# A change to a kernel

A Trainium2 kernel in Tile. Each change is traced through the code before it is run; then its result is given, and at the end why.

## The inputs

The reference program's inputs, by name, type and shape:

~~~text
x: float32 [16, 1024, 256]
adj: int32 [16, 1024, 1024]
L0_gnn_W: float32 [4, 256, 64]
L0_gnn_a_src: float32 [4, 5, 64]
L0_gnn_a_dst: float32 [4, 5, 64]
L0_gnn_bias: float32 [4, 64]
L0_gnn_ln_gamma: float32 [4, 64]
L0_gnn_ln_beta: float32 [4, 64]
L1_gnn_gamma1: float32 [256]
L1_gnn_beta1: float32 [256]
L1_gnn_gamma2: float32 [256]
L1_gnn_beta2: float32 [256]
L1_gnn_W1: float32 [256, 1024]
L1_gnn_b1: float32 [1024]
L1_gnn_W2: float32 [1024, 256]
L1_gnn_b2: float32 [256]
~~~

## The kernel

This version passes the check below. Parts that the changes do not touch are left out, as marked.

~~~python
import math
from contextlib import ExitStack
import concourse.bass as bass
import concourse.tile as tile
from concourse import mybir
from concourse._compat import with_exitstack
from concourse.masks import make_identity
F32 = mybir.dt.float32
BF16 = mybir.dt.bfloat16
I32 = mybir.dt.int32
U8 = mybir.dt.uint8
AF = mybir.ActivationFunctionType
OP = mybir.AluOpType
PSUM = bass.MemoryType.PSUM
P = 128
NEG0 = -1e9
NEG1 = -1e30
EPS_HEAD = 1e-6
# ... lines 19 to 24 stand in the diff
    tc: tile.TileContext,
    x: bass.AP,
    adj: bass.AP,
    w0: bass.AP,
    a_src: bass.AP,
    a_dst: bass.AP,
    bias0: bass.AP,
    lng0: bass.AP,
    lnb0: bass.AP,
    gamma1: bass.AP,
    beta1: bass.AP,
    gamma2: bass.AP,
    beta2: bass.AP,
    w1: bass.AP,
    b1: bass.AP,
    w2: bass.AP,
    b2: bass.AP,
# ... lines 42 to 48 stand in the diff
    DFF = w1.shape[1]
    H1 = 8
    HD = D // H1
    NB = N // P
    DC = D // P
    FC = DFF // P
    HALF = 512
    NH = N // HALF
    BPH = HALF // P
    Q = 32
    TILE = 64
    PAIR = 2
    GB = 2
    QUAD = 4
    NEAR0 = math.sqrt(0.5 - 2.0**-10)
    NEAR1 = math.sqrt(0.5 + 2.0**-10)
# ... lines 65 to 83 stand in the diff
    nc.vector.memset(spread, 0.0)
    for h in range(H0):
        nc.vector.memset(spread[h * Q : h * Q + 1, :], 1.0)
    unit = const.tile([P, Q], F32, name="unit")
    nc.vector.memset(unit, 0.0)
# ... lines 89 to 101 left out
    apart = [const.tile([P, H0, Q], F32, name=f"apart{g}") for g in range(GB)]
    for t in apart:
        nc.vector.memset(t, 0.0)
    terms = ((a_src, nc.sync, w0e[:, :, D + H0 : D + 2 * H0]), (a_dst, nc.scalar, w0e[:, :, D : D + H0]))
    at = one.tile([P, 3, PAIR, HO, T], F32, name="v0")
    vectors = [at[:, i, :, :, :] for i in range(3)] + [one.tile([P, PAIR, HO, T], F32, name="xl")]
    for i, (src, queue, _) in enumerate(terms):
        for pair in range(H0 // PAIR):
            queue.dma_start(
                vectors[i * PAIR + pair].rearrange("p h e t -> p (h e t)"),
                bass.AP(
# ... lines 113 to 117 left out
    def rows(queue, src, name):
        t = const.tile([P, D], F32, name=name)
        queue.dma_start(t, bass.AP(tensor=src.tensor, offset=src.offset, ap=[[0, P], [1, D]]))
        return t
    bias0_r = rows(nc.scalar, bias0, "bias0_r")
    for i, (_, _, dst) in enumerate(terms):
        for c in range(DC):
            t = two.tile([P, H0, HO], F32, name="z")
            for pair in range(H0 // PAIR):
                heads = slice(pair * PAIR, (pair + 1) * PAIR)
                nc.vector.tensor_mul(
                    t[:, heads, :],
# ... lines 130 to 132 left out
            nc.vector.tensor_reduce(dst[:, c, :], t, axis=mybir.AxisListType.X, op=OP.add)
    lng0_r, lnb0_r, b2_r = [
        const.tile([P, D], F32, name=name) for name in ("lng0_r", "lnb0_r", "b2_r")
    ]
    g1_c, be1_c, g2_c, be2_c = [const.tile([P, DC], F32, name=name) for name in ("g1_c", "be1_c", "g2_c", "be2_c")]
# ... lines 138 to 153 stand in the diff
                nc.tensor.matmul(
                    pb[:, f : f + 1],
                    w1_sb[:, c, f * P : (f + 1) * P],
                    be2_c[:, c : c + 1],
# ... lines 158 to 164 stand in the diff
    def power(src, n, name):
        r = small.tile([P, n], F32, name=name)
        nc.gpsimd.tensor_tensor(r, src, mhalf[:, :n], op=OP.pow)
        return r
    def statistics(src, mv):
        st = small.tile([P, 6], F32, name="st")
        nc.vector.bn_stats(st, src)
        nc.vector.bn_aggr(mv, st)
    def minus_mean(mean, r, n):
        t = small.tile([P, n], F32, name=f"t{n}")
        nc.vector.scalar_tensor_tensor(t, mean, -1.0, r, op0=OP.mult, op1=OP.mult)
        return t
    def scale_shift(dst, src, t, r, n):
        for g in range(n):
            nc.scalar.activation(dst[:, g, :], src[:, g, :], AF.Identity, bias=t[:, g : g + 1], scale=r[:, g : g + 1])
    banks0 = [{"busy": False, "readers": [], "taken": i} for i in range(2)]
    def bank0(shape, dtype=F32):
        i = min((i for i in range(2) if not banks0[i]["busy"]), key=lambda i: banks0[i]["taken"])
# ... lines 183 to 189 stand in the diff
        return ps_s.tile(shape, F32, name="ps")
    def transpose_rows(dst, src, scale=None, shift=None):
        pt = side_bank([P, DC, GB, P])
        for g in range(GB):
            for c in range(DC):
                nc.tensor.transpose(pt[:, c, g, :], src[:, g, c * P : (c + 1) * P], ident)
        pt = pt.rearrange("p c g q -> p c (g q)")
        if scale is None:
            nc.scalar.copy(dst, pt)
        else:
            for c in range(DC):
# ... lines 201 to 224 stand in the diff
        nc.sync.dma_start(t, x[b, k * P : (k + count) * P, :].rearrange("(g p) d -> p g d", p=P))
    adj_blocks = {}
    x_blocks = {}
    def load_adj(i):
        b, k = divmod(i, NB)
        if b < B:
            ak = adj_blocks[i] = three.tile([P, N], BF16, name="ak")
            nc.gpsimd.dma_start(ak, adj[b, k * P : (k + 1) * P, :])
    def load_blocks(i):
        b, k = divmod(i, NB // GB)
        if b < B:
            xk = x_blocks[i] = two.tile([P, GB, D], F32, name="xk")
            load_x(xk, b, k * GB, GB)
    def prepare(b, hb, esr, v0, dinv, mask):
        def turn_mask(k):
            i = b * NB + k
            ak = adj_blocks.pop(i)
            pt, _ = bank0([P, NB, P], BF16)
            for j in range(NB):
                nc.tensor.transpose(pt[:, j, :], ak[:, j * P : (j + 1) * P], identb)
            nc.scalar.activation(
                mask[k // BPH][:, :, k % BPH * P : (k % BPH + 1) * P],
                pt,
                AF.Square,
                bias=shift_c,
                scale=-(NEAR0 + NEAR1),
                accum_out=types[:, i : i + 1],
            )
            load_adj(i + 3)
        for k in range(0, NB, GB):
            i = b * (NB // GB) + k // GB
            load_blocks(i + 1)
# ... lines 257 to 265 stand in the diff
            for g in range(GB):
                ph, bank = bank0([P, D + 2 * H0])
                for c in range(DC):
                    nc.tensor.matmul(ph, xT[:, c, g * P : (g + 1) * P], w0e[:, c, :], start=c == 0, stop=c == DC - 1)
                nc.scalar.copy(apart[g][:, :, 0], ph[:, D + H0 : D + 2 * H0])
# ... lines 271 to 284 stand in the diff
        for g in range(GB):
            nc.tensor.transpose(es[:, g, :], apart[g].rearrange("p h q -> p (h q)"), ident)
        nc.scalar.copy(dst, es.rearrange("p g q -> p (g q)"))
        yield from ()
    def values0(v, ph):
        t = two.tile([P, H0, HO], F32, name="z")
        nc.vector.tensor_add(t.rearrange("p h e -> p (h e)"), ph[:, 0:D], bias0_r)
        nc.vector.tensor_mul(v[:, :, 0:HO], t, v[:, :, HO : HO + 1].to_broadcast([P, H0, HO]))
        yield from ()
    def attention0(b, hb, v0, esr, dinv, factors, mask, rinv):
        groups = [(n, pair) for n in range(NH) for pair in range(H0 // PAIR)]
        steps = [(n, hd, j4) for n in range(NH) for hd in range(H0) for j4 in range(0, NB, 4)]
        def spread_factor(n, pair):
            cb = two.tile([P, PAIR, HALF], F32, name="cb")
            pbs = [ps_s.tile([P, HALF], F32, name="ps") for _ in range(PAIR)]
            for e in range(PAIR):
                q = slice((pair * PAIR + e) * Q, (pair * PAIR + e + 1) * Q)
                nc.tensor.matmul(pbs[e], spread[q, :], esr[q, n * HALF : (n + 1) * HALF], start=True, stop=True)
            for e in range(PAIR):
                nc.scalar.activation(cb[:, e, :], pbs[e], AF.Exp, scale=0.99)
            return cb
        def weights(n, hd, j4):
            ps = []
            cb = cbs[n, hd // PAIR]
            for j2 in (j4, j4 + 2):
                p = four.tile([P, 2, HALF], F32, name="p0")
# ... lines 311 to 319 left out
                ps.append(p)
            return ps
        def products(ps, hd, j4, av):
            for i in range(4):
                for q in range(BPH):
                    for at in range(0, P, TILE):
                        nc.tensor.matmul(
                            av[at : at + TILE, q, :],
                            ps[i // 2][:, i % 2, q * P + at : q * P + at + TILE],
                            v0[:, j4 + i, hd, :],
                            start=j4 + i == 0 and q == 0,
# ... lines 331 to 340 stand in the diff
                bank["busy"] = True
            products(ps, hd, j4, av)
            if i + 1 < len(steps):
                ps = weights(*steps[i + 1])
            if j4 == 0 and i + 3 < len(steps) and hd % PAIR == PAIR - 1:
                g = steps[i + 3][0], steps[i + 3][1] // PAIR
                cbs[g] = spread_factor(*g)
            if j4 == NB - 4:
                t = two.tile([P, BPH, HO], F32, name="relu")
                relu = divide0(av, t, rinv[:, n * BPH : (n + 1) * BPH, hd])
# ... lines 351 to 362 stand in the diff
        complete(relu)
        h = o[:, :, hd * HO : (hd + 1) * HO]
        nc.vector.tensor_add(h, h, t)
        if hd % PAIR < PAIR - 1:
            return
        for first in range(hd):
            complete(norms[b, n, first])
        rowwise = [P, BPH, D]
        heads = slice((hd - PAIR + 1) * HO, (hd + 1) * HO)
        oh = o[:, :, heads].rearrange("p g (h e) -> p g h e", e=HO)
        per_head = [P, BPH, PAIR, HO]
        s = small.tile([P, BPH, PAIR], F32, name="s0")
        nc.vector.tensor_reduce(s, oh, axis=mybir.AxisListType.X, op=OP.add)
# ... lines 376 to 388 stand in the diff
        )
        nc.vector.tensor_scalar(v, v, 1.0 / HO, EPS_HEAD, op0=OP.mult, op1=OP.add)
        r = power(v.rearrange("p g e -> p (g e)"), BPH * PAIR, "r0").rearrange("p (g e) -> p g e", e=PAIR)
        pair = o[:, :, heads]
# ... lines 393 to 404 stand in the diff
        v2 = small.tile([P, 2, BPH], F32, name="v2")
# ... lines 406 to 427 stand in the diff
            pt = side_bank([P, GB, DC, P])
            for i in range(GB):
                for c in range(DC):
                    nc.tensor.transpose(pt[:, i, c, :], nT[:, c, (g + i) * P : (g + i + 1) * P], ident)
# ... lines 432 to 438 stand in the diff
        def exponentials(n, quad, jb):
            keys = slice(jb % BPH * P, (jb % BPH + 1) * P)
            of_keys, of_queries = half(jb // BPH)[2], half(n)[2]
            tiles = [ps_s.tile([P, HALF], F32, name="ps") for _ in range(QUAD)]
            for e in range(QUAD):
                q = slice(e * HD, (e + 1) * HD)
                nc.tensor.matmul(tiles[e], of_keys[q, quad, keys], of_queries[q, quad, :], start=True, stop=True)
            ps = []
            for e in range(0, QUAD, PAIR):
                p = six.tile([P, PAIR, HALF], F32, name="p")
                for i in range(PAIR):
                    nc.scalar.activation(p[:, i, :], tiles[e + i], AF.Exp, scale=SCALE1)
                ps.append(p)
            return ps
        def masked(n, quad, jb, ps):
            for p in ps:
                nc.vector.tensor_mul(p, p, mask[n][:, jb, None, :].to_broadcast([P, PAIR, HALF]))
        def products(quad, jb, ps, moved, held):
            values = half(jb // BPH)[1][:, jb % BPH, :, :]
            for e in range(PAIR):
                hd = quad * QUAD + e
                for at, v in ((e, values[:, hd, 0:HD]), (PAIR + e, unit)):
                    nc.tensor.matmul(
                        moved[at * Q : (at + 1) * Q, :], v, ps[0][:, e, :], start=jb == 0, stop=jb == NB - 1
                    )
            for e in range(PAIR):
                hd = quad * QUAD + PAIR + e
                for q in range(BPH):
                    for at in range(0, P, Q):
                        nc.tensor.matmul(
                            held[at : at + Q, q, e, :],
                            ps[1][:, e, q * P + at : q * P + at + Q],
                            values[:, hd, :],
                            start=jb == 0 and e == 0 and q == 0,
                            stop=jb == NB - 1 and e == PAIR - 1 and q == BPH - 1,
# ... lines 474 to 486 stand in the diff
                moved = ps_o.tile([P, HALF], F32, name="po")
                held = ps_o.tile([P, BPH, PAIR, HD + 1], F32, name="po")
            products(quad, jb, ready.pop(i - LAG), moved, held)
            if jb == NB - 1:
# ... lines 491 to 500 stand in the diff
        of_heads = o.rearrange("p k (h e) -> p k h e", e=HD)
        rinv = rinv[:, n * BPH : (n + 1) * BPH, :]
        def divide(first, sums, src):
            heads = slice(quad * QUAD + first, quad * QUAD + first + PAIR)
            nc.vector.reciprocal(rinv[:, :, heads], sums)
# ... lines 506 to 520 stand in the diff
        rowwise = [P, BPH, D]
        nc.vector.tensor_add(o, o, x1)
        mv = small.tile([P, BPH, 2], F32, name="mv1")
        for g in range(BPH):
            statistics(o[:, g, :], mv[:, g, :])
        v = small.tile([P, BPH], F32, name="v1s")
# ... lines 527 to 539 stand in the diff
        yield from ()
    def in_range(values):
        for op, bound in ((OP.max, LOW), (OP.min, HIGH)):
            seen = small.tile([P, NR], F32, name="seen")
            nc.vector.scalar_tensor_tensor(seen, values, bound, values, op0=op, op1=OP.is_equal)
            nc.vector.tensor_tensor(okr, okr, seen, op=OP.min)
    def mlp(b, halves):
        chunks = [(n, q) for n in range(NH) for q in range(0, BPH, GB)]
        def first(yT, q, f, hid):
            ph = ps_s.tile([P, GB * P], F32, name="ps")
            for c in range(DC):
                nc.tensor.matmul(
                    ph,
                    w1_sb[:, c, f * P : (f + 1) * P],
                    yT[:, c, q * P : (q + GB) * P],
# ... lines 555 to 557 left out
            nc.scalar.activation(hid[f // 4][:, f % 4, :], ph, AF.Gelu, bias=b1_sb[:, f : f + 1], scale=1.0)
        def second(n, q, g, hid, x1):
            k = n * BPH + q + g
            complete(halves[n][3])
            po = ps_o.tile([P, D], F32, name="po")
            for f in range(FC):
                nc.tensor.matmul(
                    po,
                    hid[f // 4][:, f % 4, g * P : (g + 1) * P],
                    w2_sb[:, f, :],
                    start=f == 0,
# ... lines 569 to 576 stand in the diff
            x1, yT = halves[n][:2]
            hid = []
            for f in range(FC):
                if f % 4 == 0:
# ... lines 581 to 594 stand in the diff
        mv = small.tile([P, 2], F32, name="mv")
        statistics(z[:, 0, :], mv)
# ... lines 597 to 605 stand in the diff
    norms = {}
    def finish_norms(b, n):
        for chain in [c for at, c in norms.items() if at[:2] == (b, n)]:
            complete(chain)
    place = [[0, 0.0], [0, 0.0]]
    def layer0():
        for b in range(B):
            place[0][:] = b, 0.0
            seen = three.tile([P, NR], F32, name="ranges")
            rinv1 = seen[:, 0 : NB * H1].rearrange("p (k h) -> p k h", h=H1)
            rinv0 = seen[:, NB * H1 : NB * (H1 + H0)].rearrange("p (k h) -> p k h", h=H0)
            factors = seen[:, NB * (H1 + H0) : NR].rearrange("p (k h) -> p k h", h=H0)
            hb = []
            esr = one.tile([P, N], F32, name="esr")
            dinv = two.tile([P, NB, H0], F32, name="dinv")
            v0 = one.tile([P, NB, H0, HO + 1], F32, name="v0")
            mask = [two.tile([P, NB, HALF], U8, name=f"mask{n}") for n in range(NH)]
            yield from prepare(b, hb, esr, v0, dinv, mask)
            handed[b] = seen, rinv1, mask
            yield from attention0(b, hb, v0, esr, dinv, factors, mask, rinv0)
        place[0][:] = B, 0.0
    def layer1():
        for b in range(B):
            place[1][:] = b, 0.0
            seen, rinv1, mask = handed.pop(b)
            def half(n):
                finish_norms(b, n)
                return handed[b, n]
            yT = [two.tile([P, DC, HALF], F32, name="yT") for _ in range(NH)]
            halves = {}
            def done(n, o, heads):
                x1 = handed[b, n][0]
# ... lines 638 to 645 stand in the diff
            in_range(seen)
# ... lines 647 to 652 stand in the diff
        for (start, low), (end, high) in zip(COURSE, COURSE[1:]):
            if done < end:
                return b + low + (high - low) * (done - start) / (end - start)
        return b + COURSE[-1][1]
    for i in range(3):
# ... lines 658 to 674 stand in the diff
    nc.vector.tensor_scalar(right, types, N / 2 + 2.0, None, op0=OP.is_lt)
    nc.vector.tensor_reduce(ok, right, axis=mybir.AxisListType.X, op=OP.min)
    least = const.tile([P, 1], F32, name="least_r")
    nc.vector.tensor_reduce(least, okr, axis=mybir.AxisListType.X, op=OP.min)
    nc.vector.tensor_tensor(ok, ok, least, op=OP.min)
@with_exitstack
def general_path(
    ctx: ExitStack,
    tc: tile.TileContext,
    x: bass.AP,
    adj: bass.AP,
    w0: bass.AP,
    a_src: bass.AP,
    a_dst: bass.AP,
    bias0: bass.AP,
    lng0: bass.AP,
    lnb0: bass.AP,
    gamma1: bass.AP,
    beta1: bass.AP,
    gamma2: bass.AP,
    beta2: bass.AP,
    w1: bass.AP,
    b1: bass.AP,
    w2: bass.AP,
    b2: bass.AP,
    out: bass.AP,
):
    nc = tc.nc
    B, N, D = x.shape
    H0, _, HO = w0.shape
    T = a_src.shape[2]
    DFF = w1.shape[1]
    H1 = 8
    HD = D // H1
    NB = N // P
    DC = D // P
    FC = DFF // P
    HALF = 512
    NH = N // HALF
# ... lines 714 to 718 left out
    const = ctx.enter_context(tc.tile_pool(name="const", bufs=1))
    one = ctx.enter_context(tc.tile_pool(name="one", bufs=1))
    two = ctx.enter_context(tc.tile_pool(name="two", bufs=2))
    three = ctx.enter_context(tc.tile_pool(name="three", bufs=3))
    small = ctx.enter_context(tc.tile_pool(name="small", bufs=4))
    ps_s = ctx.enter_context(tc.tile_pool(name="ps_s", bufs=2, space=PSUM))
    ps_t = ctx.enter_context(tc.tile_pool(name="ps_t", bufs=2, space=PSUM))
    ps_o = ctx.enter_context(tc.tile_pool(name="ps_o", bufs=2, space=PSUM))
    ident = const.tile([P, P], F32, name="ident")
    make_identity(nc, ident)
    sel = const.tile([3 * G, R], BF16, name="sel")
    nc.vector.memset(sel, 0.0)
    for g in range(3):
        nc.vector.tensor_copy(sel[g * G : g * G + R, :], ident[g * G : g * G + R, g * G : g * G + R])
# ... lines 733 to 739 left out
    for name, src in (("asrc", a_src), ("adst", a_dst)):
# ... lines 741 to 747 left out
        avec.append(a)
    def rows(src, name):
        t = const.tile([P, D], F32, name=name)
        nc.scalar.dma_start(t, bass.AP(tensor=src.tensor, offset=src.offset, ap=[[0, P], [1, D]]))
# ... lines 752 to 766 left out
    def rstd(var, eps, n):
        v = small.tile([P, n], F32, name=f"v{n}")
        nc.vector.tensor_scalar(v, var, eps, None, op0=OP.add)
        r = small.tile([P, n], F32, name=f"r{n}")
        nc.gpsimd.tensor_tensor(r, v, mhalf[:, :n], op=OP.pow)
        return r
    def normalise(dst, src):
        st = small.tile([P, 6], F32, name="st")
        nc.vector.bn_stats(st, src)
        mv = small.tile([P, 2], F32, name="mv")
# ... lines 777 to 779 left out
    def norm_affine(dst, src, g, b):
        t = two.tile([P, D], F32, name="na")
# ... lines 782 to 784 left out
    def transpose_rows(dst, src, k):
        pt = ps_t.tile([P, BPH, P], F32, name="pt")
        for c in range(DC):
            nc.tensor.transpose(pt[:, c, :], src[:, k, c * P : (c + 1) * P], ident)
        nc.scalar.copy(dst[:, :, k * P : (k + 1) * P], pt[:, :DC, :])
    def prepare(xb):
        xT = two.tile([P, DC, N], F32, name="fT")
        for k in range(NB):
            transpose_rows(xT, xb, k)
        h = one.tile([P, NB, D], F32, name="h")
        for k in range(NB):
            ph = ps_o.tile([P, D], F32, name="po")
            for c in range(DC):
                nc.tensor.matmul(ph, xT[:, c, k * P : (k + 1) * P], w0f[:, c, :], start=c == 0, stop=c == DC - 1)
            nc.vector.tensor_copy(h[:, k, :], ph)
        hT = one.tile([P, DC, N], F32, name="big")
        for m in range(DC):
            ph = ps_s.tile([P, N], F32, name="ps")
            for n in range(NH):
                cols = slice(n * HALF, (n + 1) * HALF)
                for c in range(DC):
                    nc.tensor.matmul(
                        ph[:, cols], w0f[:, c, m * P : (m + 1) * P], xT[:, c, cols], start=c == 0, stop=c == DC - 1
                    )
            nc.scalar.copy(hT[:, m, :], ph)
        parts = []
        for name, a in zip(("es3", "ed3"), avec):
            pe = ps_s.tile([P, N], F32, name="ps")
# ... lines 813 to 816 left out
            e3 = two.tile([3 * G, N], BF16, name=name)
            rest = one.tile([3 * G, N], F32, name="rest")
# ... lines 819 to 826 left out
            parts.append(e3)
        return h, parts[0], parts[1]
    def masks(b, k, neg1):
        ak = two.tile([P, N], I32, name="ak")
        nc.sync.dma_start(ak, adj[b, k * P : (k + 1) * P, :])
        mt = two.tile([P, T, N], U8, name="mt")
        for t in range(T):
            nc.gpsimd.tensor_scalar(mt[:, t, :], ak, float(t + 1), None, op0=OP.is_equal)
        neg0 = two.tile([P, N], F32, name="neg0")
# ... lines 836 to 838 left out
    def logits0(k, hd, es3, ed3, mt, neg0, sums):
        w = two.tile([P, N], F32, name="w")
        for t in range(T):
            yield
            r = hd * T + t
            e = ps_s.tile([P, N], F32, name="ps")
# ... lines 845 to 860 left out
        p = three.tile([P, N], F32, name="p")
        nc.vector.scalar_tensor_tensor(p, w, 0.01, w, op0=OP.mult, op1=OP.max)
        mx = small.tile([P, 1], F32, name="mx")
        nc.vector.tensor_tensor_reduce(p, p, neg0, 1.0, -3e38, OP.add, OP.max, mx)
        nmx = small.tile([P, 1], F32, name="nmx")
        nc.vector.tensor_scalar(nmx, mx, -1.0, None, op0=OP.mult)
        nc.scalar.activation(p, p, AF.Exp, bias=nmx, scale=1.0, accum_out=sums[:, hd : hd + 1])
        return p
    def after0(k, av, sums, xb, h, x1, nrm):
        rinv = small.tile([P, H0], F32, name="rinv0")
        nc.vector.reciprocal(rinv, sums)
        o = two.tile([P, H0, HO], F32, name="o")
        nc.vector.tensor_mul(o, av, rinv[:, :, None].to_broadcast([P, H0, HO]))
        of = o.rearrange("p h e -> p (h e)")
        nc.gpsimd.tensor_add(of, of, bias0_r)
        nc.vector.scalar_tensor_tensor(of, of, 0.0, h[:, k, :], op0=OP.max, op1=OP.add)
        mv = small.tile([P, H0, 2], F32, name="mv0")
        for hd in range(H0):
            st = small.tile([P, 6], F32, name="st")
# ... lines 880 to 887 left out
        normalise(x1[:, k, :], of)
        norm_affine(nrm[:, k, :], x1[:, k, :], g1_r, be1_r)
    def logits1(k, hd, nT, neg1, sums, mxs):
        c, q = divmod(hd * HD, P)
        s = ps_s.tile([P, N], F32, name="ps")
        for n in range(NH):
            cols = slice(n * HALF, (n + 1) * HALF)
            nc.tensor.matmul(
                s[:, cols], nT[q : q + HD, c, k * P : (k + 1) * P], nT[q : q + HD, c, cols], start=True, stop=True
            )
        p = three.tile([P, N], F32, name="p")
        mx = mxs[:, hd : hd + 1]
        nc.vector.tensor_tensor_reduce(p, s, neg1[:, k, :], SCALE1, -3e38, OP.add, OP.max, mx)
        nmx = small.tile([P, 1], F32, name="nmx")
        nc.vector.tensor_scalar(nmx, mx, -1.0, None, op0=OP.mult)
        nc.scalar.activation(p, p, AF.Exp, bias=nmx, scale=1.0, accum_out=sums[:, hd : hd + 1])
        return p
    def after1(k, av, sums, mxs, x1, xs, yT):
        edge = small.tile([P, H1], F32, name="edge")
        nc.vector.tensor_scalar(edge, mxs, NEG1 / 10, None, op0=OP.is_gt)
        rinv = small.tile([P, H1], F32, name="rinv1")
        nc.vector.reciprocal(rinv, edge)
        nc.vector.tensor_mul(edge, edge, rinv)
        nc.vector.reciprocal(rinv, sums)
        nc.vector.tensor_mul(rinv, rinv, edge)
        o = two.tile([P, H1, HD], F32, name="o")
        nc.vector.tensor_mul(o, av, rinv[:, :, None].to_broadcast([P, H1, HD]))
        of = o.rearrange("p h e -> p (h e)")
# ... lines 916 to 920 left out
        pt = ps_t.tile([P, BPH, P], F32, name="pt")
# ... lines 922 to 924 left out
    def mlp(b, yT, xs):
        for n in range(NH):
            cols = slice(n * HALF, (n + 1) * HALF)
            hid = one.tile([P, FC, HALF], F32, name="big")
            for f in range(FC):
                ph = ps_s.tile([P, HALF], F32, name="ps")
# ... lines 931 to 935 left out
            for q in range(BPH):
                k = n * BPH + q
                po = ps_o.tile([P, D], F32, name="po")
# ... lines 939 to 946 left out
    def attention(nheads, width, front, values, after):
        todo = [(k, hd) for k in range(NB) for hd in range(nheads)]
        acc, weights, turned = {}, {}, {}
        def products(k, hd):
            if hd == 0:
                acc[k] = ps_o.tile([P, nheads, width], F32, name="po")
# ... lines 953 to 965 left out
        def turn(k, hd):
            p = weights.pop((k, hd))
            pT = turned[k, hd] = three.tile([P, NB, P], F32, name="pT")
            for g in range(NH):
                pt = ps_t.tile([P, BPH, P], F32, name="pt")
# ... lines 971 to 978 left out
        for i in range(len(todo) + len(stages) - 1):
            running = [f(*todo[i - s]) for s, f in enumerate(stages) if 0 <= i - s < len(todo)]
            while running:
                running = [r for r in running if next(r, running) is not running]
    with tc.For_i(0, B) as b:
# ... lines 984 to 987 left out
        x1 = one.tile([P, NB, D], F32, name="x1")
        nrm = one.tile([P, NB, D], F32, name="nrm")
        nT = two.tile([P, DC, N], F32, name="fT")
# ... lines 991 to 996 left out
        def done0(k, av):
# ... lines 998 to 1001 left out
        yT = two.tile([P, DC, N], F32, name="fT")
# ... lines 1003 to 1013 left out
def tile_two_graph_layers(ctx: ExitStack, tc: tile.TileContext, *args: bass.AP):
# ... lines 1015 to 1019 left out
    with tc.tile_pool(name="ps_v", bufs=1, space=PSUM) as ps_v, tc.tile_pool(name="sb_v", bufs=1) as sb_v:
        ident = sb_v.tile([P, P], F32, name="ident_v")
# ... lines 1022 to 1037 left out
def kernel(**inputs):
# ... lines 1039 to 1048 left out
    arrays, args = {}, []
    for name in _INS:
        a = _np.ascontiguousarray(laid[name])
        arrays[f"in_{name}_dram"] = a
        args.append(nc.dram_tensor(f"in_{name}_dram", a.shape, _mybir.dt.from_np(a.dtype), kind="ExternalInput").ap())
    shape = tuple(laid["x"].shape)
    args.append(nc.dram_tensor("out_0_dram", shape, F32, kind="ExternalOutput").ap())
# ... lines 1056 to 1059 left out
~~~

## The check

Each version is built for the chip and then run in the instruction-level simulator with its race detector on. The run must end, and the outputs must be finite and agree with the reference within bounds. A version can fail by a data race, a semaphore race, a deadlock, NaN or inf, wrong values, a read of memory that it has not written, or a refusal by the build. The simulator fills memory that was never written with NaN and refuses most reads of bytes that still belong to an earlier tile. Tile gives a tile its slot at its first write; tiles of one tag take their slots in the order in which the code first writes them, while other ready work may be reordered; a deadlock over slots is found when the kernel is built.

## Change 1, to the kernel above

~~~diff
--- before.py
+++ after.py
@@ -19,6 +19,82 @@
 EPS = 1e-5
 LOW = 1e-30
 HIGH = 1e20
+class Engine:
+    def __init__(self, pace, name):
+        self.pace, self.name = pace, name
+    def __getattr__(self, op):
+        method = getattr(getattr(self.pace.nc, self.name), op)
+        def call(*args, **kwargs):
+            self.pace.enter(self.name, op, args, kwargs)
+            return method(*args, **kwargs)
+        return call
+class Ring:
+    def __init__(self, pace, pool, bufs):
+        self.pace, self.pool, self.bufs, self.taken = pace, pool, bufs, {}
+    def tile(self, shape, dtype, name):
+        t = self.pool.tile(shape, dtype, name=name)
+        taken = self.taken.setdefault(name, [])
+        self.pace.read[t.tensor.name] = self.ready(name)
+        taken.append(t.tensor.name)
+        return t
+    def ready(self, name, count=1):
+        taken = self.taken.get(name, [])
+        return max([self.pace.through(t) for t in taken[-self.bufs :][:count] if len(taken) >= self.bufs] + [0.0])
+class Pace:
+    LATENCY = {"tensor": 0.2, "scalar": 0.2, "vector": 0.12, "gpsimd": 0.2, "sync": 4.0}
+    def __init__(self, nc):
+        self.nc = nc
+        self.free = dict.fromkeys(self.LATENCY, 0.0)
+        self.written, self.read = {}, {}
+        self.array = self.table = None
+        for name in self.LATENCY:
+            setattr(self, name, Engine(self, name))
+    def __getattr__(self, name):
+        return getattr(self.nc, name)
+    def through(self, tile):
+        return max(self.written.get(tile, 0.0), self.read.get(tile, 0.0))
+    def now(self):
+        return self.free["tensor"]
+    def cost(self, engine, op, aps, kwargs):
+        n = max(a.free_size() for a in aps)
+        if engine == "tensor":
+            double = aps[1].dtype == F32
+            if op == "transpose":
+                array, t = (P, P), 0.107 if double else 0.054
+            else:
+                array = aps[1].shape[0], aps[1].free_size()
+                t = aps[0].free_size() * (4 if double else 1) / 2400 * (array[0] / P) * (max(array[1], 32) / P)
+            if array != self.array:
+                self.array, t = array, t + 0.1
+            return t
+        if engine == "scalar":
+            t = 0.0
+            func = next((a for a in kwargs.values() if a in (AF.Exp, AF.Gelu)), None)
+            if func is not None and func != self.table:
+                self.table, t = func, 1.28
+            if "accum_out" in kwargs:
+                t += 0.2
+            if n <= 8:
+                return t + 0.1
+            return t + (0.13 + n / 1450 if aps[1].space == PSUM else 0.2 + n / 1050)
+        if engine == "vector":
+            return 0.17 if n <= 16 else 0.075 + n / 960
+        return 0.35 + 0.2 * n
+    def enter(self, engine, op, args, kwargs):
+        aps = [a for a in (*args, *kwargs.values()) if isinstance(a, bass.AP)]
+        out, ins = aps[0].tensor.name, [a.tensor.name for a in aps[1:]]
+        if op == "dma_start":
+            start = max(self.now(), self.through(out))
+            self.written[out] = start + self.LATENCY["sync"]
+            return
+        start = max([self.free[engine], self.read.get(out, 0.0)] + [self.written.get(i, 0.0) for i in ins if i != out])
+        end = self.free[engine] = start + self.cost(engine, op, aps, {**kwargs, "func": args[2] if len(args) > 2 else None})
+        self.written[out] = max(self.written.get(out, 0.0), end + self.LATENCY[engine])
+        if "accum_out" in kwargs:
+            out = kwargs["accum_out"].tensor.name
+            self.written[out] = max(self.written.get(out, 0.0), end + self.LATENCY[engine])
+        for i in ins:
+            self.read[i] = max(self.read.get(i, 0.0), end)
 @with_exitstack
 def fast_path(
     ctx: ExitStack,
@@ -42,7 +118,7 @@
     out: bass.AP,
     ok: bass.AP,
 ):
-    nc = tc.nc
+    nc = Pace(tc.nc)
     B, N, D = x.shape
     H0, _, HO = w0.shape
     T = a_src.shape[2]
@@ -65,19 +141,17 @@
     SCALE1 = 1.0 / math.sqrt(HD)
     assert H0 * HO == D and PAIR * HO == P and H0 * Q == P and DC * P == D and NB * P == N
     const = ctx.enter_context(tc.tile_pool(name="const", bufs=1))
-    one = ctx.enter_context(tc.tile_pool(name="one", bufs=1))
-    two = ctx.enter_context(tc.tile_pool(name="two", bufs=2))
-    three = ctx.enter_context(tc.tile_pool(name="three", bufs=3))
-    four = ctx.enter_context(tc.tile_pool(name="four", bufs=4))
-    six = ctx.enter_context(tc.tile_pool(name="six", bufs=6))
-    small = ctx.enter_context(tc.tile_pool(name="small", bufs=3))
-    ps_s = ctx.enter_context(tc.tile_pool(name="ps_s", bufs=4, space=PSUM))
-    ps_a = ctx.enter_context(tc.tile_pool(name="ps_a", bufs=1, space=PSUM))
-    ps_o = ctx.enter_context(tc.tile_pool(name="ps_o", bufs=2, space=PSUM))
+    def ring(name, bufs, **kwargs):
+        return Ring(nc, ctx.enter_context(tc.tile_pool(name=name, bufs=bufs, **kwargs)), bufs)
+    one, two, three, four, six = [ring(n, i) for n, i in (("one", 1), ("two", 2), ("three", 3), ("four", 4), ("six", 6))]
+    small = ring("small", 3)
+    ps_s = ring("ps_s", 4, space=PSUM)
+    ps_a = ring("ps_a", 1, space=PSUM)
+    ps_o = ring("ps_o", 2, space=PSUM)
     E = mybir.EngineType
     ctx.enter_context(tc.manual_schedule(engines={E.PE, E.Activation, E.DVE, E.Pool}))
     ident = const.tile([P, P], F32, name="ident")
-    make_identity(nc, ident)
+    make_identity(nc.nc, ident)
     identb = const.tile([P, P], BF16, name="identb")
     nc.vector.tensor_copy(identb, ident)
     spread = const.tile([P, P], F32, name="spread")
@@ -138,16 +212,18 @@
     w1_sb = const.tile([P, DC, DFF], F32, name="w1_sb")
     w2_sb = const.tile([P, FC, D], F32, name="w2_sb")
     b1_sb = const.tile([P, FC], F32, name="b1_sb")
+    def at_time(t):
+        return lambda: t
     def later_weights():
         for t, src in ((lng0_r, lng0), (lnb0_r, lnb0), (b2_r, b2)):
             nc.sync.dma_start(t, bass.AP(tensor=src.tensor, offset=src.offset, ap=[[0, P], [1, D]]))
         for t, src in ((g1_c, gamma1), (be1_c, beta1), (g2_c, gamma2), (be2_c, beta2)):
             nc.sync.dma_start(t, src.rearrange("(c p) -> p c", p=P))
         nc.sync.dma_start(b1_sb, b1.rearrange("c p -> p c"))
-        yield 6.0
+        yield "tensor", at_time(nc.now() + 6.0)
         nc.sync.dma_start(w1_sb, w1.rearrange("(c p) f -> p c f", p=P))
         nc.sync.dma_start(w2_sb, w2.rearrange("(c p) d -> p c d", p=P))
-        yield 24.0
+        yield "tensor", at_time(nc.now() + 24.0)
         pb = ps_o.tile([P, FC], F32, name="po")
         for f in range(FC):
             for c in range(DC):
@@ -158,7 +234,7 @@
                     start=c == 0,
                     stop=c == DC - 1,
                 )
-        yield 3.5
+        yield "vector", pb
         nc.vector.tensor_add(b1_sb, b1_sb, pb)
         for c in range(DC):
             nc.vector.tensor_scalar(w1_sb[:, c, :], w1_sb[:, c, :], g2_c[:, c : c + 1], None, op0=OP.mult)
@@ -183,7 +259,11 @@
         for chain in banks0[i]["readers"]:
             complete(chain)
         banks0[i].update(readers=[], taken=1 + max(bank["taken"] for bank in banks0))
-        return ps_a.tile(shape, dtype, name=f"acc{i}"), banks0[i]
+        return ps_a.tile(shape, dtype, f"acc{i}"), banks0[i]
+    def bank0_ready():
+        return min(ps_a.ready(f"acc{i}") for i in range(2) if not banks0[i]["busy"])
+    def side_ready():
+        return bank0_ready() if place[1][1] < ATTN1 else ps_s.ready("ps")
     def side_bank(shape):
         if place[1][1] < ATTN1:
             return bank0(shape)[0]
@@ -201,24 +281,27 @@
                 nc.scalar.activation(
                     dst[:, c, :], pt[:, c, :], AF.Identity, bias=shift[:, c : c + 1], scale=scale[:, c : c + 1]
                 )
-    clock = [0.0]
     chains = []
-    def begin(chain, wait):
-        chains.append([clock[0] + wait, chain])
+    def when(needs):
+        return max([n() if callable(n) else nc.written.get(n.tensor.name, 0.0) for n in needs] + [0.0])
+    def begin(chain, engine, *needs):
+        chains.append([chain, engine, needs])
     def run(item):
-        wait = next(item[1], None)
-        if wait is None:
+        step = next(item[0], None)
+        if step is None:
             chains.remove(item)
         else:
-            item[0] = clock[0] + wait
-    def advance(cost):
-        clock[0] += cost
-        for item in list(chains):
-            if item[0] <= clock[0]:
-                run(item)
+            item[1:] = step[0], step[1:]
+    def advance():
+        for _ in range(2):
+            for item in list(chains):
+                if item in chains and when(item[2]) <= max(nc.now(), nc.free[item[1]]):
+                    run(item)
+    def waits(chain):
+        return any(item[0] is chain for item in chains)
     def complete(chain):
         for item in list(chains):
-            if item[1] is chain:
+            if item[0] is chain:
                 while item in chains:
                     run(item)
     def load_x(t, b, k, count):
@@ -257,9 +340,9 @@
             xk = x_blocks.pop(i)
             xT = one.tile([P, DC, GB * P], F32, name="xT")
             transpose_rows(xT, xk)
-            yield 0.45
+            yield 0.45, bank0_ready
             turn_mask(k)
-            yield 0.5
+            yield 0.5, bank0_ready, xT
             if k % BPH == 0:
                 finish_norms(b - 1, k // BPH)
                 hb.append(one.tile([P, BPH, D], F32, name=f"hb{k // BPH}"))
@@ -271,14 +354,14 @@
                 nc.scalar.activation(v0[:, k + g, :, HO], ph[:, D : D + H0], AF.Exp)
                 nc.scalar.activation(dinv[:, k + g, :], ph[:, D : D + H0], AF.Exp, scale=-0.99)
                 bank["readers"] = [values0(v0[:, k + g, :, :], ph)]
-                begin(bank["readers"][0], 1.0)
+                begin(bank["readers"][0], "vector", ph)
                 nc.scalar.copy(hb[-1][:, (k + g) % BPH, :], ph[:, 0:D])
-                yield 0.9
+                yield 0.9, bank0_ready
                 if g == 0:
                     turn_mask(k + 1)
-                    yield 0.5
+                    yield 0.5, bank0_ready, xT
             turning = turn_sources(esr[:, k * P : (k + GB) * P])
-            begin(turning, 0.4)
+            begin(turning, "tensor", bank0_ready, *apart)
         complete(turning)
     def turn_sources(dst):
         es, _ = bank0([P, GB, P])
@@ -331,10 +414,10 @@
                             stop=j4 + i == NB - 1 and q == BPH - 1,
                         )
         cbs = {groups[0]: spread_factor(*groups[0])}
-        yield 1.0
+        yield 1.0,
         nc.vector.tensor_copy(factors, v0[:, :, :, HO])
         ps = weights(*steps[0])
-        yield 1.0
+        yield 1.0, bank0_ready, *ps
         for i, (n, hd, j4) in enumerate(steps):
             if j4 == 0:
                 av, bank = bank0([P, BPH, HO + 1])
@@ -351,12 +434,12 @@
                 norms[b, n, hd] = after0(b, n, hd, t, relu, hb[n])
                 bank["busy"] = False
                 bank["readers"] = [relu]
-                begin(relu, 2.3)
-                begin(norms[b, n, hd], 3.8)
-            yield 2.0
+                begin(relu, "vector", av)
+                begin(norms[b, n, hd], "vector", lambda: nc.now() + 1.0 if waits(relu) else 0.0, t)
+            yield (2.0, *ps, *([bank0_ready] if j4 == NB - 4 else []))
     def divide0(av, t, rinv):
         nc.vector.reciprocal(rinv, av[:, :, HO])
-        yield 0.3
+        yield "scalar", rinv
         for q in range(BPH):
             nc.scalar.activation(t[:, q, :], av[:, q, 0:HO], AF.Relu, scale=rinv[:, q : q + 1])
     def after0(b, n, hd, t, relu, o):
@@ -376,13 +459,13 @@
         nc.vector.scalar_tensor_tensor(
             oh, s[:, :, :, None].to_broadcast(per_head), -1.0 / HO, oh, op0=OP.mult, op1=OP.add
         )
-        yield 1.2
+        yield "scalar", o
         sq = one.tile([P, BPH, PAIR * HO], F32, name="sq")
         nc.scalar.activation(sq, o[:, :, heads], AF.Square)
         if hd == H0 - 1:
             xl = one.tile(rowwise, F32, name="xl")
             load_x(xl, b, n * BPH, BPH)
-        yield 1.5
+        yield "vector", sq
         v = small.tile([P, BPH, PAIR], F32, name="v0s")
         nc.vector.tensor_reduce(
             v, sq.rearrange("p g (h e) -> p g h e", e=HO), axis=mybir.AxisListType.X, op=OP.add
@@ -393,12 +476,12 @@
         nc.vector.tensor_mul(pair, pair, lng0_r[:, None, heads].to_broadcast([P, BPH, PAIR * HO]))
         if hd == H0 - 1:
             nc.vector.tensor_add(xl, xl, lnb0_r[:, None, :].to_broadcast(rowwise))
-        yield 2.0
+        yield "vector", r
         nc.vector.tensor_mul(oh, oh, r[:, :, :, None].to_broadcast(per_head))
         if hd < H0 - 1:
             return
         nc.vector.tensor_add(o, o, xl)
-        yield 1.0
+        yield "vector", o
         mv = small.tile([P, BPH, 2], F32, name="mv0")
         for g in range(BPH):
             statistics(o[:, g, :], mv[:, g, :])
@@ -406,22 +489,23 @@
         nc.vector.tensor_scalar(v2[:, 0, :], mv[:, :, 1], 1.0 + EPS, EPS * EPS, op0=OP.mult, op1=OP.add)
         nc.vector.tensor_scalar(v2[:, 1, :], mv[:, :, 1], EPS, None, op0=OP.add)
         r2 = power(v2.rearrange("p i g -> p (i g)"), 2 * BPH, "r2")
-        yield 4.0
+        yield "vector", r2
         t = minus_mean(mv[:, :, 0], r2[:, 0:BPH], BPH)
         ratio = small.tile([P, BPH], F32, name="ratio")
         nc.vector.tensor_mul(ratio, v2[:, 0, :], r2[:, 0:BPH])
         nc.vector.tensor_mul(ratio, ratio, r2[:, BPH : 2 * BPH])
-        yield 1.5
+        yield "scalar", t
         normed = one.tile(rowwise, F32, name="sq")
         scale_shift(normed, o, t, r2, BPH)
-        yield 2.5
+        yield "tensor", normed, side_ready
         nT = two.tile([P, DC, HALF], F32, name="nT")
         for g in range(0, BPH, GB):
             transpose_rows(nT[:, :, g * P : (g + GB) * P], normed[:, g : g + GB, :], g1_c, be1_c)
-            yield 1.2
+            yield "tensor", normed, side_ready
         x1 = three.tile(rowwise, F32, name="x1")
         for g in range(BPH):
             nc.scalar.mul(x1[:, g, :], normed[:, g, :], ratio[:, g : g + 1])
+        yield "tensor", nT, side_ready
         v1 = three.tile([P, BPH, H1, HD + 1], F32, name="v1")
         nc.vector.memset(v1[:, :, :, HD], 1.0)
         for g in range(0, BPH, GB):
@@ -432,7 +516,7 @@
             nc.scalar.copy(
                 v1[:, g : g + GB, :, 0:HD], pt.rearrange("p g c (h e) -> p g (c h) e", e=HD)
             )
-            yield 0.8
+            yield "tensor", nT, side_ready
         handed[b, n] = x1, v1, nT
     def attention1(half, mask, rinv, done):
         steps = [(n, quad, jb) for n in range(NH) for quad in range(H1 // QUAD) for jb in range(NB)]
@@ -474,13 +558,17 @@
                         )
         LAG = 2
         ready = {}
+        def logits_ready():
+            return ps_s.ready("ps", QUAD)
+        def outs_ready():
+            return ps_o.ready("po", 2)
         for i in range(len(steps) + LAG):
             if i < len(steps):
                 ready[i] = exponentials(*steps[i])
             if 0 <= i - 1 < len(steps):
                 masked(*steps[i - 1], ready[i - 1])
             if i < LAG:
-                yield 1.0
+                yield 1.0, logits_ready
                 continue
             n, quad, jb = steps[i - LAG]
             if jb == 0:
@@ -491,10 +579,10 @@
                 if quad == 0:
                     o = one.tile([P, BPH, D], F32, name="o0")
                 chain = heads_out(n, quad, moved, held, o, rinv)
-                begin(chain, 0.0)
+                begin(chain, "vector", held)
                 if quad == H1 // QUAD - 1:
                     done(n, o, chain)
-            yield 2.5
+            yield (2.5, logits_ready, *ready.get(i - LAG + 1, ()), *([outs_ready] if jb == NB - 1 else []))
     def heads_out(n, quad, moved, held, o, rinv):
         oT = two.tile([P, HALF], F32, name="oT1")
         nc.scalar.copy(oT, moved)
@@ -506,15 +594,15 @@
             nc.vector.tensor_mul(
                 of_heads[:, :, heads, :], src, rinv[:, :, heads][:, :, :, None].to_broadcast([P, BPH, PAIR, HD])
             )
-        yield 0.0
+        yield "vector", held
         divide(PAIR, held[:, :, :, HD], held[:, :, :, 0:HD])
-        yield 1.5
+        yield "tensor", oT, side_ready
         pt = side_bank([P, BPH, QUAD, Q])
         for q in range(BPH):
             nc.tensor.transpose(
                 pt[:, q, :, :].rearrange("p e z -> p (e z)"), oT[:, q * P : (q + 1) * P], ident
             )
-        yield 1.5
+        yield "vector", pt
         divide(0, pt[:, :, PAIR:, 0], pt[:, :, 0:PAIR, :])
     def finish1(o, x1, yT, heads):
         complete(heads)
@@ -527,13 +615,12 @@
         nc.vector.tensor_scalar(v, mv[:, :, 1], EPS, None, op0=OP.add)
         r = power(v, BPH, "r1")
         nc.vector.tensor_add(x1, x1, o)
-        yield 2.0
-        yield 2.0
+        yield "vector", r
         t = minus_mean(mv[:, :, 0], r, BPH)
-        yield 1.5
+        yield "scalar", t
         scale_shift(o, o, t, r, BPH)
         for g in range(0, BPH, GB):
-            yield 2.5
+            yield "tensor", o, side_ready
             transpose_rows(yT[:, :, g * P : (g + GB) * P], o[:, g : g + GB, :])
     def add_bias2(x1):
         nc.vector.tensor_add(x1, x1, b2_r[:, None, :].to_broadcast([P, BPH, D]))
@@ -569,8 +656,12 @@
                     stop=f == FC - 1,
                 )
                 if f == FC // 2 - 1:
-                    yield 1.75
-            begin(last_norm(b, k, po, x1[:, q + g, :]), 1.5)
+                    yield 1.75,
+            begin(last_norm(b, k, po, x1[:, q + g, :]), "vector", po)
+        def units_ready():
+            return ps_s.ready("ps", 2)
+        def before_ready():
+            return ps_o.ready("po")
         before = []
         for n, q in chunks:
             complete(halves[n][2])
@@ -581,14 +672,14 @@
                     hid.append(three.tile([P, 4, GB * P], F32, name="hid"))
                 first(yT, q, f, hid)
                 if f % 2 == 1:
-                    yield 1.75
+                    yield (1.75, *((before_ready,) if f < 2 * GB and before else (units_ready, yT)))
                     if f < 2 * GB and before:
                         yield from second(*before.pop(0))
-                        yield 1.75
+                        yield 1.75, units_ready
             before = [(n, q, g, hid, x1) for g in range(GB)]
         for part in before:
             yield from second(*part)
-            yield 1.75
+            yield 1.75, before_ready
     def last_norm(b, k, po, x1):
         z = four.tile([P, 1, D], F32, name="z")
         nc.vector.tensor_add(z[:, 0, :], po, x1)
@@ -597,9 +688,9 @@
         v = small.tile([P, 1], F32, name="v")
         nc.vector.tensor_scalar(v, mv[:, 1:2], EPS, None, op0=OP.add)
         r = power(v, 1, "r")
-        yield 3.5
+        yield "vector", r
         t = minus_mean(mv[:, 0:1], r, 1)
-        yield 1.5
+        yield "scalar", t
         scale_shift(z, z, t, r, 1)
         nc.sync.dma_start(out[b, k * P : (k + 1) * P, :], z[:, 0, :])
     handed = {}
@@ -638,8 +729,8 @@
                 chain = finish1(o, x1, yT[n], heads)
                 bias = add_bias2(x1)
                 halves[n] = x1, yT[n], chain, bias
-                begin(chain, 6.0)
-                begin(bias, 20.0 + 20.0 * n)
+                begin(chain, "vector", lambda: nc.now() + 1.0 if waits(heads) else 0.0, o)
+                begin(bias, "vector", at_time(nc.now() + 24.0))
             yield from attention1(half, mask, rinv1, done)
             complete(weights_of_later)
             yield from mlp(b, halves)
@@ -647,6 +738,7 @@
     WORK0 = NB // GB * 3.25 + 2.0 + NB * H0 // 2 * 2.0
     ATTN1 = 2.0 + 2.5 * (NH * NB * H1 // QUAD)
     WORK1 = ATTN1 + NB // GB * (1.75 * FC / 2 + 3.5 * GB)
+    SLACK = 0.12
     COURSE = [(0.0, 1.0), (ATTN1, 1.45), (WORK1 - 18.0, 2.0), (WORK1, 2.0)]
     def wanted():
         b, done = place[1]
@@ -658,17 +750,25 @@
         load_adj(i)
     load_blocks(0)
     weights_of_later = later_weights()
-    begin(weights_of_later, 3.0)
-    streams = [layer0(), layer1()]
+    begin(weights_of_later, "tensor", at_time(3.0))
+    streams, needs = [layer0(), layer1()], [(), ()]
     while any(streams):
-        lead = streams[0] and (place[0][0] + place[0][1] / WORK0 < wanted() or not streams[1])
-        which = 0 if lead else 1
-        cost = next(streams[which], None)
-        if cost is None:
-            streams[which] = None
+        (b0, done0), target = place[0], wanted()
+        at0 = b0 + done0 / WORK0
+        which = 0 if streams[0] and (at0 < target or not streams[1]) else 1
+        if all(streams):
+            late = [when(n) - nc.now() for n in needs]
+            other = 1 - which
+            allowed = at0 < min(target + SLACK, place[1][0] + 2.05) if other == 0 else at0 > target - SLACK
+            if allowed and late[which] > max(late[other], 0.0) + 0.3:
+                which = other
+        step = next(streams[which], None)
+        if step is None:
+            streams[which], needs[which] = None, ()
         else:
-            place[which][1] += cost
-            advance(cost)
+            place[which][1] += step[0]
+            needs[which] = step[1:]
+        advance()
     while chains:
         run(chains[0])
     right = const.tile([P, B * NB], F32, name="right")
~~~

### Trace

1. The hunks in order.
   - New classes `Engine`, `Ring` and `Pace`: build-time Python bookkeeping that forwards each call unchanged.
   - `nc = Pace(tc.nc)` in `fast_path`.
   - Pools `one`, `two`, `three`, `four`, `six`, `small`, `ps_s`, `ps_a`, `ps_o` wrapped in `Ring`, same `bufs`. `make_identity(nc.nc, ident)`.
   - `later_weights` yields an engine plus needs.
   - `bank0` passes the name positionally. New `bank0_ready`, `side_ready`.
   - `begin`, `run`, `advance`, `complete` rewritten over `[chain, engine, needs]`.
   - Yields in `prepare`, `attention0`, `divide0`, `after0`, `attention1`, `heads_out`, `finish1`, `mlp`, `last_norm` carry needs.
   - `SLACK = 0.12` and a main loop that may pick the other stream.
   No shape, operand or pool size changes; what changes is issue order on PE, Activation, DVE and Pool, kept as written by `manual_schedule`.

2. Does the wrapper change tags? `Ring.tile` assigns to `t` but passes `name=name`. In the old code `rows` and `apart{g}` rely on distinct names in a `bufs=1` pool, and `acc{i}` has no variable at all, so the name decides the tag. `ps_a.tile(shape, dtype, f"acc{i}")` matches the signature `(shape, dtype, name)`. Tags are unchanged.

3. Does `enter` always find operands? `memset(spread, 0.0)` passes one AP; the vector cost uses only `max`. The tensor cost reads `aps[0]` and `aps[1]`, present for matmul and transpose. The scalar cost reads `aps[1]`, the source. `args[2]` is the function for an activation, an AP for `scalar.mul`; it is only compared with two enum values. DMA returns early. All engines used have a `LATENCY` key. Nothing breaks on the printed lines.

4. Do the yields match their consumers? Stream yields are tuples: `1.0,` and `1.75,` are one-tuples, so `step[0]` is a number and `step[1:]` empty. Chain yields start with an engine string, and `item[1:] = step[0], step[1:]` restores three fields. `second` is driven by `yield from` inside `mlp`, so it yields numbers, correctly. `turn_sources` and `values0` yield nothing. `bank0_ready` takes `min` over non-busy banks: only one `av` is busy at once (set at `j4 == 0`, cleared at `j4 == NB - 4`), so it is never empty.

5. Does a chain read before its producer is issued? `after0` begins with `complete(relu)`, and `finish1` with `complete(heads)`. `second` has `complete(halves[n][3])`, and `mlp` has `complete(halves[n][2])`. These orders hold whatever the model predicts. Data order across engines is made by Tile.

6. Can `pt` in `heads_out` lose its bank? After the transposes it yields `"vector", pt`; another `bank0` may take the same `acc{i}` first. The new writer then waits on PE for the later DVE `divide`. A cycle needs a DVE operation, ahead of that `divide`, that depends on PE or ACT work behind the stuck transpose. `Ring.tile` records the old tile's time in `read`, so the stuck PE operation moves `now()` to at least the written time of `pt`. The next visit of that chain therefore runs the `divide`. A same-pass norm chain that forces `relu` is held by `nc.now() + 1.0 if waits(relu)`, unless DVE's clock is over 1 ahead. A narrow chance remains.

7. Ring `nT`, two slots. With `PAIR * HO == P` and `H0 * Q == P`, H0 = 4, HO = 64, D = 256; the masks and halves are consistent with N = 1024, NB = 8. Then WORK0 = 13 + 2 + 32 = 47 and ATTN1 = 2 + 2.5·32 = 82. The tile for (b+1, 0) reuses that of (b, 0), read throughout `attention1(b)`. Its chain begins in step i = 7, at 29/47 = 0.617, so at0 = b + 1.617. With the slack it needs a target above 1.497; at ATTN1 the target is 1.45. The writer comes after all of `attention1(b)` has been issued. That closes.

8. Ring `x1`, three slots: (b+1, 1) reuses (b, 0), last read by `last_norm` of the second chunk. If FC is 8 (the value is not printed), WORK1 = 138 and both chunks of half 0 have been through `second` by about 114. The last norm chain begins at at0 = 1.957, thus target at least 1.837, done about 109. Before its `x1` write come `sq`, two pow results (about 1.95 each for eight columns), an `xl` load modelled at 4, statistics and two sets of transposes. About ten units pass, against five needed, and the first half's release needs even less. The margin is thinner but present.

9. Masks, two slots: the third graph's mask needs `attention1(b)` over. Entry to graph b+2 needs target + 0.12 above 2, done about 112, beyond 82. The cap 2.05 stops before k = 4, at 2.138. It closes.

10. Can layer 1 overtake layer 0 and find `handed[b, 1]` missing? `half(1)` is first called in `exponentials` with jb = 4, run when done = 7. The target there is b + 1 + 0.45·7/82 = b + 1.038, less 0.12 gives 0.918. Layer 0 may still stand at 45/47 = 0.957 with its last step unrun, so `allowed` alone does not forbid it. The lookup would then raise at build.

11. The late test has to hold too: `late[which] > max(late[other], 0.0) + 0.3`. At 0.957 layer 0 waits only for `*ps`, a fixed modelled time already issued to DVE, a few microseconds off. Each layer 1 step spends four exponentials on ACT, about 0.48 each, and its next need `logits_ready` moves some 2 later each time, while `now()` rises towards the fixed time of `ps`. Reaching i = 4 would take five layer 1 steps in a row, or a lag built earlier. After one or two, layer 1's lateness exceeds layer 0's and the choice returns. It is not shown to occur.

12. PSUM groups: `start` and `stop` flags and regions are unmoved. Interleaving other PE work between groups in other banks leaves their bits alone, since the Trainium skill's page on PSUM says a first matmul clears only its own bank and quadrants.

13. Weighing: the change reorders issue only, with data dependencies left to Tile. The riskiest access is `handed[b, 1]` through `half(1)`, held by the lateness comparison, then the slot order of `acc{i}` and `x1`, held by the pacing bounds. No fault is certain on any line printed. The forecast is a pass, with a slot deadlock as the main alternative.

Verdict before the run: it passes the check (chance of passing: 72 in 100).

### Result

The version deadlocked.

~~~text
DeadlockException: Deadlock detected!
Tile xk_1470 (needed by I-1471, InstDMACopy from kernel.py::29) is waiting for a slot of tag 'xk' (without tag= or offset=, a tile's tag is its name) of pool 'two' (bufs=2); all of that tag's slots are held by xk_1254, xk_343.
Tile xl_3851 (needed by I-3852, InstDMACopy from kernel.py::29) is waiting for a slot of tag 'xl' (without tag= or offset=, a tile's tag is its name) of pool 'one' (bufs=1); all of that tag's slots are held by xl_1302.
Tile sq_1111 (needed by I-1112, InstActivation from kernel.py::29) is waiting for a slot of tag 'sq' (without tag= or offset=, a tile's tag is its name) of pool 'one' (bufs=1); all of that tag's slots are held by sq_1106.
Tile acc0_1135 (needed by I-1136, InstMatmult from kernel.py::29) is waiting for a slot of tag 'acc0' (without tag= or offset=, a tile's tag is its name) of pool 'ps_a' (bufs=1); all of that tag's slots are held by acc0_1028.
If the tiles on a line above must be live at the same time, raise bufs= for their tag or give some of them another tag.
  line 1156, in kernel: with _tile.TileContext(nc) as tc:
~~~

## Trying a fix

`sq_1111` (I-1112, an activation) waits for the only slot of `sq`, held by `sq_1106`. The numbering fits `normed`: one tile, then the four activations of `scale_shift`, 1107 to 1110. So I-1112 is the `AF.Square` of another `after0` chain, likely (0, 1, 1), while (0, 0, 3) is suspended at the new `yield "tensor", normed, side_ready`. The later `nc.scalar.mul(x1...` still has to read `normed`, but stands behind I-1112 on the in-order ScalarE. The `acc0`, `xl` and `xk` lines likely follow from that stall. `after0` completes earlier heads of its own half only; the fixed waits kept the halves apart. A repair must finish the previous half before `sq` is taken. `o0`, also single, is likewise unguarded between halves.

~~~diff
--- before.py
+++ after.py
@@ -461,4 +461,5 @@
         )
         yield "scalar", o
+        finish_norms(b, n - 1)
         sq = one.tile([P, BPH, PAIR * HO], F32, name="sq")
         nc.scalar.activation(sq, o[:, :, heads], AF.Square)
@@ -559,4 +560,5 @@
         LAG = 2
         ready = {}
+        tails = []
         def logits_ready():
             return ps_s.ready("ps", QUAD)
@@ -578,9 +580,11 @@
             if jb == NB - 1:
                 if quad == 0:
+                    for tail in tails:
+                        complete(tail)
                     o = one.tile([P, BPH, D], F32, name="o0")
                 chain = heads_out(n, quad, moved, held, o, rinv)
                 begin(chain, "vector", held)
                 if quad == H1 // QUAD - 1:
-                    done(n, o, chain)
+                    tails.append(done(n, o, chain))
             yield (2.5, logits_ready, *ready.get(i - LAG + 1, ()), *([outs_ready] if jb == NB - 1 else []))
     def heads_out(n, quad, moved, held, o, rinv):
@@ -732,4 +736,5 @@
                 begin(chain, "vector", lambda: nc.now() + 1.0 if waits(heads) else 0.0, o)
                 begin(bias, "vector", at_time(nc.now() + 24.0))
+                return chain
             yield from attention1(half, mask, rinv1, done)
             complete(weights_of_later)
~~~

Every reader of the first half's `normed` is now issued before the second half takes `sq`; across graphs `finish_norms` in `prepare` already does this. `xl` gains the same order, and `o0` is taken only after `finish1` of the previous half. No tile is added. Forced transposes may take an `acc` bank whose `pt` in `heads_out` still lacks its `divide`, and the later slots of `x1` and `po` were never reached, so a hidden second deadlock remains possible; a pass is likelier. Chance of passing: 64 in 100.

The patched version read memory that it had not written, or went out of bounds.

~~~text
RuntimeError: Attempt to read data for sbuf tensor esr_170 (id: 40) accessed memory that's uninitialized
~~~

### A second try, on top of the first

The deadlock is gone; a second fault that it hid now shows. `esr_170` is read where nothing was written. `esr` is read by the matmul in `spread_factor` and written by `turn_sources`, one chain per pair of blocks. The change replaced that chain's fixed wait of 0.4 by `begin(turning, "tensor", bank0_ready, *apart)`. With `prepare` itself retaking both banks, `bank0_ready` likely stays ahead of `now()`, so the chain can stay pending. The next block rebinds `turning`, and the final `complete(turning)` forces the last one only; earlier columns stay unwritten, and `apart` is overwritten. Each chain must be forced before `apart` is rewritten. `heads_out` has the same gap: it waits on `side_ready`, yet `finish1` completes only the last quad's chain.

~~~diff
--- before.py
+++ after.py
@@ -347,4 +347,6 @@
                 finish_norms(b - 1, k // BPH)
                 hb.append(one.tile([P, BPH, D], F32, name=f"hb{k // BPH}"))
+            if k > 0:
+                complete(turning)
             for g in range(GB):
                 ph, bank = bank0([P, D + 2 * H0])
@@ -583,4 +585,6 @@
                         complete(tail)
                     o = one.tile([P, BPH, D], F32, name="o0")
+                if quad > 0:
+                    complete(chain)
                 chain = heads_out(n, quad, moved, held, o, rinv)
                 begin(chain, "vector", held)
~~~

Every `turn_sources` is now issued before the next block writes `apart`, so all columns of `esr` precede the first `spread_factor`. The first quad's `heads_out` is issued before the second's begins, so `finish1` reads a whole `o`. Chains already done are untouched and no tile is added. The build got past slot allocation last time, but the issue order shifts again; a bank held by a pending `pt` could still deadlock, so the forecast leans only moderately to a pass. Chance of passing: 68 in 100.

The patched version passed the check.

The pass bears out that unforced `turn_sources` chains left `esr` unwritten; that `bank0_ready` held them back is likely, not shown. The patch cures both faults, though it was not run on a chip. A chain still waiting at a guard is issued in one go. The first try's "must finish the previous half" is stricter than the rule: it is enough that the remaining reads of `normed`, with the work they wait for, are issued before `sq` is taken. The guards for `o0` and for the first `heads_out` were not tested alone. `pt` in `heads_out` still registers no reader with its bank.

## Why change 1 failed

Two rules decide the case. Under `manual_schedule` an in-order engine may not be handed a write to a single-slot tag while a read of the earlier tile, or work that such a read waits for, is still to be issued on that engine. For `sq`, only the fixed delays, such as 1.2, 1.5 and 2.5, kept (b, 0, 3) and (b, 1, 1) to that.

A reader also has to be issued after its writer: Tile orders accesses in the order in which the code writes them and cannot wait for a write that comes later. For the earlier blocks' columns of `esr` that rested on the delay of 0.4, which always ran out.

On a chip. The build stops while the instructions are being ordered, so no program exists and nothing reaches a chip.

The trace in hindsight. No step visited the tag `sq`. Step 8 only lists it: "Before its `x1` write come `sq`", as a delay that helps. Step 7 on `nT`, step 8 on `x1` and step 9 on the masks test reuse, but the single slot shared by `sq` and `normed` was passed over.

Step 5 looked at the right function and stopped at `complete(relu)`. The lines `for first in range(hd):` and `complete(norms[b, n, first])` cover one n only, so nothing orders (b, 0, 3) against (b, 1, 1). The same step asks whether a chain's output is read before it is issued, which is the second fault, and lists forced chains without asking which are not forced. Step 4 names `turn_sources` but asks only what it yields, not whether each one runs before `esr` is read. Its "so it yields numbers" is false as well: `second` yields one-tuples, which is what `step[0]` needs.

Step 13 is false in "with data dependencies left to Tile" as a comfort: Tile adds the slot wait, and the order of issue makes it a cycle; for `esr` the order of issue itself was wrong. Its "slot order of `acc{i}` and `x1`" leaves out `sq`; of its two, only `acc0` stands in the message, as a wait that likely follows. Its "riskiest access", `handed[b, 1]`, raised nothing: the build got past that lookup to the ordering that found the deadlock.

To carry over. Where a change replaces fixed delays between generator chains by modelled readiness, take each tag with few slots that a chain holds across a yield, and check that the holder's remaining reads, with the work they wait for, are sure to be issued before the first write that reuses the slot, where one in-order engine carries both. A line that forces the chain makes it sure, and so does a delay that always runs out in time. Then take each chain that writes what others read, and check that every such chain, not just the last, is sure to be issued before the read.
